# A change to a kernel

A Trainium2 kernel in raw Bass. Each change is traced through the code before it is run; then its result is given, and at the end why.

## The inputs

From the reference program:

~~~python
kernel_name = 'mk_recurrent_d1_jaxref_r8_9c4b99'
~~~

The reference program's inputs, by name, type and shape:

~~~text
L0_attn_u: float32 [2, 1024, 512]
L0_attn_Lambda_ri: float32 [64, 2]
L0_attn_p_ri: float32 [64, 2]
L0_attn_q_ri: float32 [64, 2]
L0_attn_Vc_ri: float32 [64, 64, 2]
L0_attn_Ct_ri: float32 [1, 64, 2]
L0_attn_Bp: float32 [64, 1]
L0_attn_D: float32 [1]
L0_attn_log_step: float32 [1]
L0_ffn_w1: float32 [1376, 512]
L0_ffn_w3: float32 [1376, 512]
L0_ffn_w2: float32 [512, 1376]
L0_ffn_lora_A1: float32 [16, 512]
L0_ffn_lora_B1: float32 [1376, 16]
L0_ffn_lora_A3: float32 [16, 512]
L0_ffn_lora_B3: float32 [1376, 16]
L0_ffn_lora_A2: float32 [16, 1376]
L0_ffn_lora_B2: float32 [512, 16]
~~~

## The kernel

This version passes the check below. Parts that the changes do not touch are left out, as marked.

~~~python
from contextlib import ExitStack
import numpy as np
import concourse.bass as bass
from concourse import mybir
ALU = mybir.AluOpType
ACT = mybir.ActivationFunctionType
F32 = mybir.dt.float32
F32R = mybir.dt.float32r
P = 128
D = 512
HID = 1376
R = 16
LORA_SCALE = 2.0
ROWS = 2048
NS = 64
BLK = 512
NBLK = ROWS // BLK
RT = BLK // P
DC = D // P
HT = (HID + P - 1) // P
EPS = 1e-5
COS, MASK, SIGN, MINUS_HALF, EULER, MINUS_ONE, EPSILON, EYE = 0, 4, 6, 7, 9, 10, 14, 16
MINUS_LOG_STEP, TWO_OVER_STEP, MINUS_RE, MINUS_IM = 0, 1, 2, 3
def hs(j):
    return min(P, HID - j * P)
PAIRED_FROM = 3
def group(t):
    if t < PAIRED_FROM:
        return t, hs(t)
    t0 = t - (t - PAIRED_FROM) % 2
    return t0, hs(t0) + hs(t0 + 1)
def group_end(t):
    return t if t < PAIRED_FROM else group(t)[0] + 1
def part_chunks(t):
    if t < PAIRED_FROM:
        return range(DC)
    h = t - group(t)[0]
    return range(h * DC // 2, (h + 1) * DC // 2)
def part_cols(t):
    return len(part_chunks(t)) * group(t)[1]
LINE = 256
def tile_units(t0):
    return -(-group(t0)[1] * 4 // LINE) * LINE // 4
def w13_starts():
    at, top = {}, 0
    for t0 in sorted({group(t)[0] for t in range(HT)}):
        for kind in (1, 3):
            at[kind, t0] = top
            top += 2 * DC * tile_units(t0) * 4
    return at, top
W13_AT, W13_BYTES = w13_starts()
PART_AT = [sum(part_cols(u) for u in range(t)) for t in range(HT)]
ST_COLS = 2 * D + HID
MV_COLS = 2 * HID + D
LORA_COLS = ST_COLS + MV_COLS
A_COL = {1: 0, 3: D, 2: 2 * D}
B_COL = {1: ST_COLS, 3: ST_COLS + HID, 2: ST_COLS + 2 * HID}
FIRST_COLS = {1: 2 * D, 3: 2 * D + 2 * P}
LORA_FIRST = 2 * D + 4 * P
LANES_ST, LANES_MV = ST_COLS * R // P, MV_COLS * R // P
STACK = ((1, 0), (0, 1), (0, 0))
STACK_STEP = P // R
FACTORS_BY_DVE = 832
PLAIN = {1: 1, 3: 1, 2: -1}
A_FIRST = {1: 0, 3: D}
FOLD_FIRST = [(1, 0), (3, 0), (1, 1), (3, 1)]
def folds(place, j):
    if j == 0 or j == HT - 1:
        return []
    if j == 1:
        return {"gate": [(2, 0), (1, 2)], "up": [(3, 2), (1, 3)], "down": [(2, 1), (3, 3)]}[place]
    if place == "down":
        return [(2, j)] if j < HT - 2 else [(2, HT - 2), (2, HT - 1)]
    return [(1 if place == "gate" else 3, j + 2)] if j < HT - 2 else []
FOLDS = FOLD_FIRST + [f for j in range(HT) for p in ("gate", "up", "down") for f in folds(p, j)]
FOLD_NO = {f: n for n, f in enumerate(FOLDS)}
POOL_LO = [(1, 3), (3, 3), (3, 4)]
DVE_LO = [f for f in FOLDS if f not in POOL_LO]
NORM_AT_FIRST = {(HT - 1, "up"): (0,), (HT - 1, "down"): (1,), "out": (2, 3)}
SPLIT_AT_FIRST = {(HT - 1, "down"): (0,), "out": (1, 2, 3)}
NORM_AT = {(5, "down"): (0,), (6, "down"): (1,), (7, "down"): (2,), (8, "down"): (3,), "out": ()}
SPLIT_AT = {(6, "down"): (0,), (7, "down"): (1,), (8, "down"): (2,), (9, "down"): (3,), "out": ()}
MOMENTS_AT_FIRST = {(4, "down"): (0,), (5, "down"): (1,), (6, "down"): (2, 3)}
MOMENTS_AT = {(r, "down"): (r,) for r in range(RT)}
RECIPROCAL_AT = [(2, "down"), (3, "down")]
KAPPA_AT, KROW_AT = (5, "gate"), (6, "down")
TOEPLITZ_AT = (8, "up")
def spare_uses():
    uses = [("fold", f) for f in FOLD_FIRST] + [("B",)]
    for j in range(HT):
        for place in ("gate", "up", "down"):
            uses += [("fold", f) for f in folds(place, j)]
            if (j, place) == KAPPA_AT:
                uses.append(("kappa",))
            if (j, place) == KROW_AT:
                uses.append(("krow",))
    return uses
# ... lines 98 to 105 left out
SPARE = spare_table()
# ... lines 107 to 111 left out
def s4_constants():
    L = D
    lane = np.arange(L // 2)
    mirror = np.where(lane == 0, L // 2, L - lane)
    l = np.concatenate([lane, mirror])
    half = np.pi * l / L
    trig = np.concatenate([np.sin(half), np.cos(half)])[None, :].astype(np.float32)
    cosc = np.cos(half).reshape(4, P).T
    mask = np.ones((P, 2))
    mask[0, 0] = 0.0
    sign = np.where(np.arange(P) < NS, 1.0, -1.0)[:, None]
    powers = np.tile([-0.5, -0.5, np.e, -1.0, -1.0, -1.0, -1.0, EPS, EPS], (P, 1))
    lanes = np.concatenate([cosc, mask, sign, powers, np.eye(P)], axis=1).astype(np.float32)
    t = np.arange(L // 2) + 0.5
    lc, ls = lane, np.where(lane == 0, L // 2, lane)
    cos_rows = np.cos(2 * np.pi * ((lc[:, None] * t[None, :]) % L) / L) / L
    sin_rows = -np.sin(2 * np.pi * ((ls[:, None] * t[None, :]) % L) / L) / L
    dft = np.concatenate([cos_rows, sin_rows]).reshape(4, P, L // 2).transpose(1, 0, 2).astype(np.float32)
    return trig, lanes, np.ascontiguousarray(dft)
def build(nc, x, xT, w1, w3, w2, lora, lora_st, lora_mv, s4_lanes, s4_vc, s4_bp, s4_scalars, trig, lanes, dft, outT):
    ctx = ExitStack()
    with ctx:
        base = (nc.sbuf_base + 63) // 64 * 64
        def at(name, shape, off, dt=F32):
            return nc.alloc_sbuf_tensor_at(name, shape, dt, offset=base + off)
        top = [0]
        def put(name, shape, dt=F32, line=32):
            off = (top[0] + line - 1) // line * line
            top[0] = off + int(np.prod(shape[1:])) * 4
            return at(name, shape, off, dt)
        w13 = put("w13", [P, W13_BYTES // 4], F32R, LINE)
        w2f_off = top[0]
        w2f = put("w2f", [P, HT, 2, D], F32R, LINE)
        xt_off = top[0]
        xt = put("xt", [P, 2, 2, DC, BLK], F32R, LINE)
        ghl = put("ghl", [P, 2, BLK], F32R, LINE)
        tzs = put("tzs", [P, 2, D], F32R, LINE)
        lora_off = top[0]
        lst = put("lora_stack", [P, LORA_COLS], F32R)
        xn_off = top[0]
# ... lines 152 to 176 left out
        top[0] = w2f_off + s4_tile * 2 * D * 4
# ... lines 178 to 189 left out
        gate = at("gate", [P, 2, BLK], lora_off + DC * BLK * 4)
        rows_next = at("rows_next", [P, 2, D], lora_off + (DC + 2) * BLK * 4)
# ... lines 192 to 195 left out
        k_dram = nc.dram_tensor("k_scratch", [P, P + D], F32, kind="Internal")
        scales_dram = nc.dram_tensor("scales_scratch", [2, BLK], F32, kind="Internal")
        def bank(name):
            return ctx.enter_context(nc.psum_tensor(name, [P, BLK], F32))
        h1, h3 = bank("h1"), bank("h3")
        sp = [bank("spare0"), bank("spare1")]
        f = [bank(f"f{i}") for i in range(DC)]
        conv = [sp[0], sp[1], h3, h1]
        OUT_ORDER = (3, 2, 1, 0)
        def sem(name):
            return ctx.enter_context(nc.semaphore(name))
        x_in = [sem(f"x_in{i}") for i in range(RT)]
# ... lines 208 to 214 left out
        out_done, scales_stored, k_stored = sem("out_done"), sem("scales_stored"), sem("k_stored")
        stats_done, stats_seen, moments_ready = sem("stats_done"), sem("stats_seen"), sem("moments_ready")
        eps_added, rstd_ready, shift_step, shift_ready = map(sem, ("eps_added", "rstd_ready", "shift_step", "shift_ready"))
# ... lines 218 to 223 left out
        wlo_done, wlo_pool = sem("wlo_done"), sem("wlo_pool")
        spread_hi, spread_lo = sem("spread_hi"), sem("spread_lo")
        spare_free = [sem("spare_free0"), sem("spare_free1")]
        h1_ready, h3_ready, silu_done, g_done = map(sem, ("h1_ready", "h3_ready", "silu_done", "g_done"))
        ghi_done, glo_done, g_used = map(sem, ("ghi_done", "glo_done", "g_used"))
        g_cleared, table_loaded = sem("g_cleared"), sem("table_loaded")
        conv_ready, f_ready, gate_done, conv_used, res_done = map(
            sem, ("conv_ready", "f_ready", "gate_done", "conv_used", "res_done"))
        small_ready, den_ready, mag_ready, inv_ready, res_ready = map(
# ... lines 233 to 235 left out
        krow_ready, krow_copied, krow_done, tz_hi, tz_lo = map(
            sem, ("krow_ready", "krow_copied", "krow_done", "tz_hi", "tz_lo"))
        s4_step = sem("s4_step")
        pads_cleared = sem("pads_cleared")
        def w13_tile(kind, j, hl):
            t0 = group(j)[0]
            n = DC * tile_units(t0)
            s = W13_AT[kind, t0] // 4 + hl * n
            u = (j - t0) * P
            return w13[:, s:s + n].rearrange("p (c u) -> p c u", c=DC)[:, :, u:u + P]
        def folded(kind, j, hl):
            if kind == 2:
                return w2f[0:hs(j), j, hl, :]
            t0, units = group(j)
            n = DC * tile_units(t0)
            s = W13_AT[kind, t0] // 4 + hl * n
            chunks = part_chunks(j)
            return w13[:, s:s + n].rearrange("p (c u) -> p c u", c=DC)[:, chunks[0]:chunks[-1] + 1, 0:units]
        def raw_slot(kind, j):
            return (kind - 1) * 2 + j % 2
        def raw_tile(kind, j):
            s = raw_slot(kind, j)
            if kind == 2:
                return raw[0:hs(j), s, :]
            return raw[:, s, 0:part_cols(j)].rearrange("p (c u) -> p c u", u=group(j)[1])
        def fold_cols(kind, j):
            return D if kind == 2 else part_cols(j)
        def wait_split(eng, kind, j):
            if (kind, j) in POOL_LO:
                eng.wait_ge(wlo_pool, POOL_LO.index((kind, j)) + 1)
            else:
                eng.wait_ge(wlo_done, DVE_LO.index((kind, j)) + 1)
        def resid(par, c):
            return xres[:, bass.ds(par * half_res + c * BLK, BLK)]
        def row_tile(b, r):
            if isinstance(b, int) and b < 2:
                return (xn, rows_1)[b][:, r, :]
            return rows_next[:, r % 2, :]
        def wait_residual(eng, b):
            if isinstance(b, int) and b == 0:
                eng.wait_ge(res0_in, 16)
            else:
                eng.wait_ge(res_in, 16 * b)
        def wait_group(eng, kind, j):
            for t in range(group(j)[0], group_end(j) + 1):
                wait_split(eng, kind, t)
        block = ctx.enter_context(nc.Block())
        @block.sync
        def _(sync):
# ... lines 285 to 292 left out
            def store_scales(b):
                sync.wait_ge(shift_ready, b * (RT // 2))
                sync.dma_start(scales_dram[:, :].rearrange("k (p r) -> p k r", r=RT), scales[:, :, :]) \
                    .then_inc(scales_stored, 16)
            def spread_scales(b):
                sync.wait_ge(scales_stored, 16 * b)
                row = bass.AP(tensor=scales_dram, offset=0, ap=[[0, P], [BLK, 2], [1, BLK]])
                sync.dma_start(scale_rows[:, :, :], row).then_inc(scale_rows_in, 16)
# ... lines 301 to 310 left out
            def load_residual(b, par):
                dst = xres[:, bass.ds(par * half_res, DC * BLK)].rearrange("p (c r) -> p c r", c=DC)
                src = xT[:, :, bass.ds(b * BLK, BLK)]
                sync.dma_start(dst, src).then_inc(res0_in if isinstance(b, int) and b == 0 else res_in, 16)
            def store(b, par):
                for n, c in enumerate(OUT_ORDER):
                    sync.wait_ge(res_done, b * DC + n + 1)
                    sync.dma_start(outT[c * P:(c + 1) * P, bass.ds(b * BLK, BLK)], resid(par, c)).then_inc(out_done, 16)
            def load_tile(r):
                sync.dma_start(xn[:, r, :], x[r * P:(r + 1) * P, :]).then_inc(x_in[r], 16)
# ... lines 321 to 365 left out
            with sync.Fori(1, NBLK - 1) as b:
                load_rows(b + 1, 0)
                sync.wait_ge(out_done, b * (DC * 16))
                load_residual(b + 1, (b + 1) % 2)
                load_rows(b + 1, 1)
                store_scales(b + 1)
                spread_scales(b + 1)
                store(b, b % 2)
            store(NBLK - 1, (NBLK - 1) % 2)
            sync.wait_ge(out_done, NBLK * DC * 16)
        @block.scalar
        def _(act):
            def fold_hi(kind, j):
                act.wait_ge(fold_added, FOLD_NO[kind, j] + 1)
                if (kind, j) == (1, rows_tile):
                    act.wait_ge(stats_done, 2 * RT)
                nc.scalar.copy(folded(kind, j, 0), raw_tile(kind, j)).then_inc(whi_done, 1)
            def rows_hi(r):
                act.wait_ge(xt_turned, r + 1)
                nc.scalar.copy(xt[:, 0, 0, :, r * P:(r + 1) * P],
                               f[r][:, :].rearrange("p (c u) -> p c u", c=DC)).then_inc(xhi_done, 1)
            def next_hi(b, c, par):
                act.wait_ge(normed, (b - 1) * DC + c + 1)
                nc.scalar.copy(xt[:, par, 0, c, :], xnt[:, par, 1, c, :]).then_inc(xhi_done, 1)
            def hidden(b, j):
                t = b * HT + j
                act.wait_ge(h1_ready, t + 1)
                if not (isinstance(b, int) and t == 0):
                    act.wait_ge(glo_done, t)
                nc.scalar.activation(g[:, :], h1[:, :], ACT.Silu).then_inc(silu_done, 1)
            def hidden_hi(b, j):
                t = b * HT + j
                act.wait_ge(g_done, t + 1)
                if j > 0:
                    act.wait_ge(g_used, b * (HT - 1) + j)
                elif not isinstance(b, int) or b > 0:
                    act.wait_ge(f_ready, b * DC)
                nc.scalar.copy(ghl[:, 0, :], g[:, :]).then_inc(ghi_done, 1)
            def rows_norm(r):
                act.wait_ge(first_shift, r + 1)
                nc.scalar.activation(xn[:, r, :], xn[:, r, :], ACT.Identity, bias=scales[:, 1, r:r + 1],
                                     scale=scales[:, 0, r:r + 1]).then_inc(xn_ready, 1)
            def out_gate(b):
                for n, c in enumerate(OUT_ORDER):
                    e = b * DC + n
                    act.wait_ge(f_ready, e + 1)
                    if n >= 2 or not isinstance(b, int) or b > 0:
                        act.wait_ge(res_done, e - 1)
                    nc.scalar.activation(gate[:, n % 2, :], f[c][:, :], ACT.Silu).then_inc(gate_done, 1)
            def body(b, par_next, first, last):
                norm_at = NORM_AT_FIRST if first else NORM_AT
                for j in range(HT):
                    for place in ("gate", "up", "down"):
                        if place == "gate" and not (first and j == 0):
                            hidden(b, j)
                        if first:
                            for kind, t in folds(place, j):
                                fold_hi(kind, t)
                        if place == "up":
                            hidden_hi(b, j)
                        for c in () if last else norm_at.get((j, place), ()):
                            next_hi(b + 1, c, par_next)
                        if first and (j, place) == (1, "gate"):
                            act.wait_ge(trig_in, 16)
                            act.wait_ge(small_ready, 1)
                            for out, trig_row, n in ((den_re, 1, MINUS_RE), (den_im, 1, MINUS_IM), (res, 0, TWO_OVER_STEP)):
                                nc.scalar.activation(out[:, :], trig_sb[:, trig_row, :], ACT.Identity,
                                                     scale=small[:, n:n + 1]).then_inc(den_ready, 1)
                        if first and (j, place) == KAPPA_AT:
                            act.wait_ge(kappa_ready, 1)
                            nc.scalar.copy(kap[:, :, :], sp[SPARE[("kappa",)][0]][:, 0:32].rearrange("p (c k) -> p c k", c=4)) \
                                .then_inc(kappa_copied, 1)
                            act.wait_ge(kappa_copied, 1)
                            act.sem_inc(spare_free[SPARE[("kappa",)][0]], 1)
                        if first and (j, place) == KROW_AT:
                            act.wait_ge(krow_ready, 1)
                            nc.scalar.copy(even_odd[:, :, :],
                                           sp[SPARE[("krow",)][0]][:, :].rearrange("p (a t) -> p a t", a=2)) \
                                .then_inc(krow_copied, 1)
                            act.wait_ge(krow_copied, 1)
                            act.sem_inc(spare_free[SPARE[("krow",)][0]], 1)
                        if first and (j, place) == TOEPLITZ_AT:
                            act.wait_ge(tz_in, 16)
                            nc.scalar.copy(tzs[:, 0, :], tz[:, :]).then_inc(tz_hi, 1)
                for c in () if last else norm_at["out"]:
                    next_hi(b + 1, c, par_next)
                out_gate(b)
            for r in (1, 2):
                act.dma_start(xn[:, r, :], x[r * P:(r + 1) * P, :]).then_inc(x_in[r], 16)
            act.wait_ge(g_cleared, 1)
            nc.scalar.activation(g[:, P:P + 1], g[:, 0:1], ACT.Silu).then_inc(table_loaded, 1)
            nc.scalar.copy(lst[:, ST_COLS:LORA_COLS], g[:, 0:1].to_broadcast([P, MV_COLS])).then_inc(stack_cleared, 1)
            rows_norm(0)
            rows_norm(1)
# ... lines 460 to 481 left out
        def _(dve):
            def fold_add(kind, j):
# ... lines 484 to 491 left out
                nc.vector.scalar_tensor_tensor(out=rt, in0=low,
                                               scalar=LORA_SCALE, in1=rt, op0=ALU.mult, op1=ALU.add) \
                    .then_inc(fold_added, 1)
                dve.wait_ge(fold_added, n + 1)
                dve.sem_inc(spare_free[bk], 1)
            def fold_lo(kind, j):
                if (kind, j) in POOL_LO:
                    return
                dve.wait_ge(whi_done, FOLD_NO[kind, j] + 1)
                nc.vector.tensor_tensor(folded(kind, j, 1), raw_tile(kind, j), folded(kind, j, 0).bitcast(F32),
                                        ALU.subtract).then_inc(wlo_done, 1)
            def rows_moments(b, r):
                i = b * RT + r
                if isinstance(b, int) and b == 0:
                    dve.wait_ge(x_in[r], 16)
                else:
                    dve.wait_ge(rows_in[r // 2], 16 * b)
                nc.vector.bn_stats(stats[:, r % 2, :], row_tile(b, r)).then_inc(stats_done, 1)
                dve.wait_ge(stats_done, i + 1)
                dve.sem_inc(stats_seen, 1)
                nc.vector.bn_aggr(moments[:, r, :], stats[:, r % 2, :]).then_inc(moments_ready, 1)
            def rows_first(r):
                rows_moments(0, r)
                dve.wait_ge(moments_ready, r + 1)
                nc.vector.tensor_scalar(scales[:, 0, r:r + 1], moments[:, r, 1:2], EPS, None, ALU.add).then_inc(first_eps, 1)
# ... lines 517 to 522 left out
            def next_shift(b, c, par):
                dve.wait_ge(scaled, (b - 1) * DC + c + 1)
                part = xnt[:, par, 1, c, :]
                nc.vector.tensor_tensor(part, part, scale_rows[:, 1, :], ALU.add).then_inc(normed, 1)
            def next_lo(b, c, par):
                dve.wait_ge(xhi_done, b * DC + c + 1)
                nc.vector.tensor_tensor(xt[:, par, 1, c, :], xnt[:, par, 1, c, :],
                                        xt[:, par, 0, c, :].bitcast(F32), ALU.subtract).then_inc(xlo_done, 1)
            def hidden_mul(b, j):
                t = b * HT + j
                dve.wait_ge(silu_done, t + 1)
                dve.wait_ge(h3_ready, t + 1)
                nc.vector.tensor_tensor(g[:, :], g[:, :], h3[:, :], ALU.mult).then_inc(g_done, 1)
            def hidden_lo(b, j):
                t = b * HT + j
                dve.wait_ge(ghi_done, t + 1)
                nc.vector.tensor_tensor(ghl[:, 1, :], g[:, :], ghl[:, 0, :].bitcast(F32),
                                        ALU.subtract).then_inc(glo_done, 1)
            def out_sum(b, par):
                for n, c in enumerate(OUT_ORDER):
                    e = b * DC + n
                    dve.wait_ge(gate_done, e + 1)
                    dve.wait_ge(conv_ready, e + 1)
                    nc.vector.tensor_tensor(gate[:, n % 2, :], gate[:, n % 2, :], conv[c][:, :], ALU.mult) \
                        .then_inc(conv_used, 1)
                    dve.wait_ge(conv_used, e + 1)
                    if c < 2:
                        dve.sem_inc(spare_free[c], 1)
                    wait_residual(dve, b)
                    nc.vector.tensor_tensor(resid(par, c), resid(par, c), gate[:, n % 2, :], ALU.add) \
                        .then_inc(res_done, 1)
            def body(b, par, par_next, first, last):
                norm_at = NORM_AT_FIRST if first else NORM_AT
                split_at = SPLIT_AT_FIRST if first else SPLIT_AT
                moments_at = MOMENTS_AT_FIRST if first else MOMENTS_AT
                late = []
                for j in range(HT):
                    for place in ("gate", "up", "down"):
                        if place == "up" and not (first and j == 0):
                            hidden_mul(b, j)
                        if first:
                            now = folds(place, j)
                            for f_ in late:
                                fold_lo(*f_)
                            for f_ in now:
                                fold_add(*f_)
                            for f_ in now[:-1]:
                                fold_lo(*f_)
                            late = now[-1:]
                        if place == "up":
                            hidden_lo(b, j)
                        if first and (j, place) in RECIPROCAL_AT:
                            n = RECIPROCAL_AT.index((j, place))
                            dve.wait_ge(mag_ready, 1)
                            part = mag[:, n * D // len(RECIPROCAL_AT):(n + 1) * D // len(RECIPROCAL_AT)]
                            nc.vector.reciprocal(part, part).then_inc(inv_ready, 1)
                        for c in () if last else norm_at.get((j, place), ()):
                            next_shift(b + 1, c, par_next)
                        for c in () if last else split_at.get((j, place), ()):
                            next_lo(b + 1, c, par_next)
                        for r in () if last else moments_at.get((j, place), ()):
                            rows_moments(b + 1, r)
                if not last:
                    for c in norm_at["out"]:
                        next_shift(b + 1, c, par_next)
                    for c in split_at["out"]:
                        next_lo(b + 1, c, par_next)
                out_sum(b, par)
            nc.vector.memset(lr[:, 0:FACTORS_BY_DVE], 0.0).then_inc(factors_dve, 1)
            rows_first(0)
            rows_first(1)
# ... lines 594 to 616 left out
        def _(pe):
            def take(b, use, first):
                bk, n = spare(b, use, first)
                if not isinstance(n, int) or n > 0:
                    pe.wait_ge(spare_free[bk], n)
                return sp[bk]
            def fold(kind, j):
                bankt = take(0, ("fold", (kind, j)), True)
                plain = j <= PLAIN[kind]
                a, bc = (A_FIRST[kind], FIRST_COLS[kind]) if plain else (A_COL[kind], B_COL[kind])
                fac = lr if plain else lst
                if (kind, j) == FOLDS[len(FOLD_FIRST)]:
                    pe.wait_ge(stack_in, 2 * len(STACK) * 16)
                if kind == 2:
                    mm = pe.matmul(bankt[0:hs(j), :], fac[:, a + j * P:a + j * P + hs(j)], fac[:, bc:bc + D],
                                   start=True, stop=True)
                else:
                    t0, units = group(j)
                    for n, c in enumerate(part_chunks(j)):
                        mm = pe.matmul(bankt[:, n * units:(n + 1) * units], fac[:, a + c * P:a + (c + 1) * P],
                                       fac[:, bc + t0 * P:bc + t0 * P + units], start=True, stop=True)
                mm.then_inc(fold_ready, 1)
# ... lines 639 to 643 left out
            def three(out, w, m, start, stop):
                pe.matmul(out, w[1], m[0], start=start, stop=False)
                pe.matmul(out, w[0], m[1], start=False, stop=False)
                return pe.matmul(out, w[0], m[0], start=False, stop=stop)
            def hidden(b, par, j, kind, out, rows=slice(0, BLK)):
                for c in range(DC):
                    if j == 0 and kind == 1 and not (isinstance(b, int) and b == 0):
                        pe.wait_ge(xlo_done, b * DC + c + 1)
                    mm = three(out[:, rows], [w13_tile(kind, j, hl)[:, c, :] for hl in (0, 1)],
                               [xt[:, par, hl, c, rows] for hl in (0, 1)], c == 0, c == DC - 1)
                return mm
            def keep_busy(n):
                for _ in range(n):
                    pe.matmul(h1[:, 0:P], g[:, 0:P], g[:, 0:P], start=True, stop=True)
            def start():
# ... lines 659 to 688 left out
            def down_wait(b, j):
                t = b * HT + j
                pe.wait_ge(ghi_done, t + 1)
                pe.wait_ge(glo_done, t + 1)
                if j == 0 and (not isinstance(b, int) or b > 0):
                    pe.wait_ge(gate_done, b * DC)
            def down_chunk(j, c):
                return three(f[c][:, :], [w2f[:, j, hl, c * P:(c + 1) * P] for hl in (0, 1)],
                             [ghl[:, hl, :] for hl in (0, 1)], j == 0, j == HT - 1)
            def down(b, j):
                down_wait(b, j)
                for c in range(DC):
                    mm = down_chunk(j, c)
                mm.then_inc(g_used, 1)
            def convolve(b, par, c_out, first):
                t = b * HT + HT
                if c_out < 2:
                    out = take(b, ("conv", b, c_out), first)
                else:
                    pe.wait_ge((g_done, silu_done)[c_out - 2], t)
                    out = conv[c_out]
                for c in range(c_out + 1):
                    k = (c_out - c) * P
                    mm = three(out[:, :], [tzs[:, hl, k:k + P] for hl in (0, 1)],
                               [xt[:, par, hl, c, :] for hl in (0, 1)], c == 0, c == c_out)
                mm.then_inc(conv_ready, 1)
            def extras(j, place):
                for kind, t in folds(place, j):
                    fold(kind, t)
                if (j, place) == KAPPA_AT:
                    bankt = take(0, ("kappa",), True)
                    pe.wait_ge(res_ready, 2)
                    pe.wait_ge(v_ready, 1)
                    for c in range(4):
                        mm = pe.matmul(bankt[:, 8 * c:8 * c + 8], res[:, c * P:(c + 1) * P], vmat[:, :],
                                       start=True, stop=True)
                    mm.then_inc(kappa_ready, 1)
                if (j, place) == KROW_AT:
                    bankt = take(0, ("krow",), True)
                    pe.wait_ge(dft_in, 16)
                    pe.wait_ge(coef_ready, 2)
                    for c in range(4):
                        half = slice(c // 2 * (D // 2), (c // 2 + 1) * (D // 2))
                        mm = pe.matmul(bankt[:, half], coef[:, c:c + 1].to_broadcast([P, P]), dft_sb[:, c, :],
                                       start=(c % 2 == 0), stop=(c % 2 == 1))
                    mm.then_inc(krow_ready, 1)
            def body(b, par, first):
                if first:
                    start()
                for j in range(1 if first else 0, HT):
                    t = b * HT + j
                    if first:
                        wait_group(pe, 1, j)
                    if j > 0:
                        pe.wait_ge(silu_done, t)
                    else:
                        pe.wait_ge(conv_used, (b - 1) * DC + 1)
                    if first and j == HT - 1:
                        pe.wait_ge(pads_cleared, 3)
                    hidden(b, par, j, 1, h1).then_inc(h1_ready, 1)
                    if first:
                        extras(j, "gate")
                    if first:
                        wait_group(pe, 3, j)
                    if j > 0:
                        pe.wait_ge(g_done, t)
                    else:
                        pe.wait_ge(conv_used, (b - 1) * DC + 2)
                    hidden(b, par, j, 3, h3).then_inc(h3_ready, 1)
                    if first:
                        extras(j, "up")
                    if j > 0:
                        if first:
                            wait_split(pe, 2, j - 1)
                        down(b, j - 1)
                    if first:
                        extras(j, "down")
                if first:
                    pe.wait_ge(tz_lo, 1)
                    wait_split(pe, 2, HT - 1)
                for n, c in enumerate(OUT_ORDER):
                    if n < DC - 1:
                        convolve(b, par, c, first)
                    if n == 0:
                        down_wait(b, HT - 1)
                    down_chunk(HT - 1, c).then_inc(f_ready, 1)
                    if n == DC - 1:
                        convolve(b, par, c, first)
            body(0, 0, True)
            with pe.Fori(1, NBLK) as b:
                body(b, b % 2, False)
        @block.gpsimd
        def _(pool):
            steps = [0]
            def then(ins):
                steps[0] += 1
                ins.then_inc(s4_step, 1)
                pool.wait_ge(s4_step, steps[0])
            def ts(out, a, scalar, op):
                return nc.gpsimd.tensor_scalar(out, a, scalar, None, op)
            def tt(out, a, c, op):
                return nc.gpsimd.tensor_tensor(out, a, c, op)
            def rows_rstd(b, r):
                two, n = slice(r, r + 2), (b - 1) * (RT // 2) + r // 2 + 1
                pool.wait_ge(moments_ready, b * RT + r + 2)
                tt(scales[:, 0, two], moments[:, two, 1], lane_c[:, EPSILON:EPSILON + 2], ALU.add).then_inc(eps_added, 1)
                pool.wait_ge(eps_added, n)
                tt(scales[:, 0, two], scales[:, 0, two], lane_c[:, MINUS_HALF:MINUS_HALF + 2], ALU.pow) \
                    .then_inc(rstd_ready, 1)
                pool.wait_ge(rstd_ready, n)
                tt(scales[:, 1, two], moments[:, two, 0], scales[:, 0, two], ALU.mult).then_inc(shift_step, 1)
                pool.wait_ge(shift_step, n)
                tt(scales[:, 1, two], scales[:, 1, two], lane_c[:, MINUS_ONE:MINUS_ONE + 2], ALU.mult) \
                    .then_inc(shift_ready, 1)
            def next_scale(b, par):
                pool.wait_ge(scale_rows_in, 16 * b)
                pool.wait_ge(res_in, 16 * b)
                for c in range(DC):
                    tt(xnt[:, par, 1, c, :], resid(par, c), scale_rows[:, 0, :], ALU.mult).then_inc(scaled, 1)
# ... lines 808 to 902 left out
            pool.dma_start(tz[:, :], shifted).then_inc(tz_in, 16)
            pool.wait_ge(xn_ready, RT)
            rows_rstd(1, 0)
            pool.wait_ge(tz_hi, 1)
            tt(tzs[:, 1, :], tz[:, :], tzs[:, 0, :].bitcast(F32), ALU.subtract).then_inc(tz_lo, 1)
            rows_rstd(1, 2)
            t0, units = group(HT - 1)
            for kind in (1, 3):
                s, n = W13_AT[kind, t0] // 4, 2 * DC * tile_units(t0)
                pad = w13[:, s:s + n].rearrange("p (q u) -> p q u", q=2 * DC)[:, :, units:2 * P]
                nc.gpsimd.memset(pad.bitcast(F32), 0.0).then_inc(pads_cleared, 1)
                pool.wait_ge(pads_cleared, kind // 2 + 1)
            nc.gpsimd.memset(w2f[hs(HT - 1):P, HT - 1, :, :].bitcast(F32), 0.0).then_inc(pads_cleared, 1)
            pool.wait_ge(pads_cleared, 3)
            pool.wait_ge(wlo_done, len(DVE_LO))
            next_scale(1, 1)
            with pool.Fori(1, NBLK - 1) as b:
                for r in range(0, RT, 2):
                    rows_rstd(b + 1, r)
                pool.wait_ge(conv_ready, b * DC)
                next_scale(b + 1, (b + 1) % 2)
def kernel(L0_attn_u, L0_attn_Lambda_ri, L0_attn_p_ri, L0_attn_q_ri, L0_attn_Vc_ri, L0_attn_Ct_ri, L0_attn_Bp,
# ... lines 925 to 931 left out
    def turned_tiles(w):
        wt = _np.asarray(w).T.reshape(DC, P, HID)
        parts = [wt[part_chunks(t)[0]:part_chunks(t)[-1] + 1, :, group(t)[0] * P:group(t)[0] * P + group(t)[1]]
                 for t in range(HT)]
        return _np.concatenate([p_.transpose(1, 0, 2).reshape(P, -1) for p_ in parts], axis=1)
# ... lines 937 to 948 left out
    bp = _np.concatenate([_np.concatenate([bp, no]), _np.concatenate([no, bp])], axis=1)
    a1, b1, a3, b3, a2, b2 = (_np.asarray(a) for a in (L0_ffn_lora_A1, L0_ffn_lora_B1, L0_ffn_lora_A3,
                                                      L0_ffn_lora_B3, L0_ffn_lora_A2, L0_ffn_lora_B2))
    lora_st = _np.concatenate([a1, a3, a2], axis=1)
    lora_mv = _np.concatenate([b1.T, b3.T, b2.T], axis=1)
    trig, lanes, dft = s4_constants()
    arrays = {
        "x": c(x), "xT": c(x.T.reshape(DC, P, ROWS).transpose(1, 0, 2)),
        "w1": c(turned_tiles(L0_ffn_w1)), "w3": c(turned_tiles(L0_ffn_w3)), "w2": c(_np.asarray(L0_ffn_w2).T),
        "lora": _np.concatenate([a1, a3, b1.T[:, :2 * P], b3.T[:, :2 * P]], axis=1),
        "lora_st": lora_st.reshape(P, LANES_ST),
        "lora_mv": lora_mv.reshape(P, LANES_MV),
# ... lines 961 to 965 left out
    args = [nc.dram_tensor(f"{k}_dram", a.shape, _mybir.dt.from_np(a.dtype), kind="ExternalInput").ap()
            for k, a in arrays.items()]
    args.append(nc.dram_tensor("outT_dram", (D, ROWS), F32, kind="ExternalOutput").ap())
# ... lines 969 to 972 left out
~~~

## The check

Each version is built for the chip and then run in the instruction-level simulator with its race detector on. The run must end, and the outputs must be finite and agree with the reference within bounds. A version can fail by a data race, a semaphore race, a deadlock, NaN or inf, wrong values, a read of memory that it has not written, or a refusal by the build. The simulator fills memory that was never written with NaN and refuses most reads of bytes that still belong to an earlier tile.

## Change 1, to the kernel above

~~~diff
--- before.py
+++ after.py
@@ -41,9 +41,24 @@
 LINE = 256
 def tile_units(t0):
     return -(-group(t0)[1] * 4 // LINE) * LINE // 4
+JOINT = HT - 2
+LAST = HID - (HT - 1) * P
+APART = P // 2
+SHARED = LAST - APART
+JOINT_COLS = 2 * group(JOINT)[1]
+JOINT_HI = {1: 0, 3: P + LAST}
+JOINT_GATE, JOINT_LAST, JOINT_UP = (0, 2 * P + 2 * P), (P, 3 * P + 2 * P), (2 * P, 4 * P + 2 * P)
+JOINT_APART = 3 * P
+def up_units():
+    tail = np.arange(JOINT * P, HID)
+    return np.concatenate([np.arange(JOINT * P), tail[P + APART:], tail[:P], tail[P:P + APART]])
 def w13_starts():
     at, top = {}, 0
     for t0 in sorted({group(t)[0] for t in range(HT)}):
+        if t0 == JOINT:
+            at[1, t0] = top
+            top += DC * 2 * JOINT_COLS * 4
+            continue
         for kind in (1, 3):
             at[kind, t0] = top
             top += 2 * DC * tile_units(t0) * 4
@@ -68,7 +83,9 @@
     if j == 0 or j == HT - 1:
         return []
     if j == 1:
-        return {"gate": [(2, 0), (1, 2)], "up": [(3, 2), (1, 3)], "down": [(2, 1), (3, 3)]}[place]
+        return {"gate": [(2, 0), (1, 2)], "up": [(3, 2), (1, 3)], "down": [(2, 1)]}[place]
+    if j == 2:
+        return {"gate": [(1, 4)], "up": [(3, 3), (3, 4)], "down": [(2, 2)]}[place]
     if place == "down":
         return [(2, j)] if j < HT - 2 else [(2, HT - 2), (2, HT - 1)]
     return [(1 if place == "gate" else 3, j + 2)] if j < HT - 2 else []
@@ -84,7 +101,7 @@
 MOMENTS_AT = {(r, "down"): (r,) for r in range(RT)}
 RECIPROCAL_AT = [(2, "down"), (3, "down")]
 KAPPA_AT, KROW_AT = (5, "gate"), (6, "down")
-TOEPLITZ_AT = (8, "up")
+TOEPLITZ_AT = (9, "up")
 def spare_uses():
     uses = [("fold", f) for f in FOLD_FIRST] + [("B",)]
     for j in range(HT):
@@ -145,6 +162,7 @@
         xt_off = top[0]
         xt = put("xt", [P, 2, 2, DC, BLK], F32R, LINE)
         ghl = put("ghl", [P, 2, BLK], F32R, LINE)
+        ups = put("ups", [LAST, BLK])
         tzs = put("tzs", [P, 2, D], F32R, LINE)
         lora_off = top[0]
         lst = put("lora_stack", [P, LORA_COLS], F32R)
@@ -201,7 +219,9 @@
         sp = [bank("spare0"), bank("spare1")]
         f = [bank(f"f{i}") for i in range(DC)]
         conv = [sp[0], sp[1], h3, h1]
-        OUT_ORDER = (3, 2, 1, 0)
+        OUT_ORDER, LAST_ORDER = (3, 2, 1, 0), (3, 0, 1, 2)
+        HALVES = (slice(0, BLK // 2), slice(BLK // 2, BLK))
+        last_halves = (conv[LAST_ORDER[3]], f[LAST_ORDER[0]])
         def sem(name):
             return ctx.enter_context(nc.semaphore(name))
         x_in = [sem(f"x_in{i}") for i in range(RT)]
@@ -226,6 +246,7 @@
         spare_free = [sem("spare_free0"), sem("spare_free1")]
         h1_ready, h3_ready, silu_done, g_done = map(sem, ("h1_ready", "h3_ready", "silu_done", "g_done"))
         ghi_done, glo_done, g_used = map(sem, ("ghi_done", "glo_done", "g_used"))
+        shared_moved, apart_moved, ups_added = sem("shared_moved"), sem("apart_moved"), sem("ups_added")
         g_cleared, table_loaded = sem("g_cleared"), sem("table_loaded")
         conv_ready, f_ready, gate_done, conv_used, res_done = map(
             sem, ("conv_ready", "f_ready", "gate_done", "conv_used", "res_done"))
@@ -237,8 +258,19 @@
             sem, ("krow_ready", "krow_copied", "krow_done", "tz_hi", "tz_lo"))
         s4_step = sem("s4_step")
         pads_cleared = sem("pads_cleared")
+        joint = w13[:, W13_AT[1, JOINT] // 4:W13_BYTES // 4].rearrange("p (c u) -> p c u", c=DC)
+        def joint_lows(j):
+            c0, c1 = part_chunks(j)[0], part_chunks(j)[-1] + 1
+            n = SHARED + P
+            return [(joint[:, c0:c1, JOINT_LAST[1] + LAST:JOINT_LAST[1] + LAST + n], slice(0, n),
+                     joint[:, c0:c1, JOINT_HI[3]:JOINT_HI[3] + n]),
+                    (joint[:, c0:c1, JOINT_APART + APART:JOINT_APART + P], slice(n, n + APART),
+                     joint[:, c0:c1, JOINT_APART:JOINT_APART + APART])]
         def w13_tile(kind, j, hl):
             t0 = group(j)[0]
+            if t0 == JOINT:
+                s = (JOINT_GATE if kind == 1 else JOINT_UP)[hl]
+                return joint[:, :, s:s + P]
             n = DC * tile_units(t0)
             s = W13_AT[kind, t0] // 4 + hl * n
             u = (j - t0) * P
@@ -247,9 +279,12 @@
             if kind == 2:
                 return w2f[0:hs(j), j, hl, :]
             t0, units = group(j)
+            chunks = part_chunks(j)
+            if t0 == JOINT:
+                s = JOINT_HI[kind] if hl == 0 else JOINT_GATE[1]
+                return joint[:, chunks[0]:chunks[-1] + 1, s:s + units]
             n = DC * tile_units(t0)
             s = W13_AT[kind, t0] // 4 + hl * n
-            chunks = part_chunks(j)
             return w13[:, s:s + n].rearrange("p (c u) -> p c u", c=DC)[:, chunks[0]:chunks[-1] + 1, 0:units]
         def raw_slot(kind, j):
             return (kind - 1) * 2 + j % 2
@@ -267,6 +302,8 @@
                 eng.wait_ge(wlo_done, DVE_LO.index((kind, j)) + 1)
         def resid(par, c):
             return xres[:, bass.ds(par * half_res + c * BLK, BLK)]
+        def gate_last(n):
+            return gate[:, n, :] if n < 2 else rows_next[:, n - 2, :]
         def row_tile(b, r):
             if isinstance(b, int) and b < 2:
                 return (xn, rows_1)[b][:, r, :]
@@ -371,8 +408,13 @@
                 store_scales(b + 1)
                 spread_scales(b + 1)
                 store(b, b % 2)
-            store(NBLK - 1, (NBLK - 1) % 2)
-            sync.wait_ge(out_done, NBLK * DC * 16)
+            b, par = NBLK - 1, (NBLK - 1) % 2
+            parts = [(c, slice(0, BLK)) for c in LAST_ORDER[:3]] + [(LAST_ORDER[3], cols) for cols in HALVES]
+            for i, (c, cols) in enumerate(parts):
+                sync.wait_ge(res_done, b * DC + i + 1)
+                sync.dma_start(outT[c * P:(c + 1) * P, b * BLK + cols.start:b * BLK + cols.stop], resid(par, c)[:, cols]) \
+                    .then_inc(out_done, 16)
+            sync.wait_ge(out_done, (NBLK * DC + 1) * 16)
         @block.scalar
         def _(act):
             def fold_hi(kind, j):
@@ -392,9 +434,20 @@
                 act.wait_ge(h1_ready, t + 1)
                 if not (isinstance(b, int) and t == 0):
                     act.wait_ge(glo_done, t)
+                if j == HT - 1:
+                    nc.scalar.activation(g[0:LAST, :], h1[0:LAST, :], ACT.Silu).then_inc(silu_done, 1)
+                    if not isinstance(b, int) or b > 0:
+                        act.wait_ge(g_done, b * HT)
+                    nc.scalar.copy(ups[APART:LAST, :], h1[LAST:P, :]).then_inc(shared_moved, 1)
+                    return
                 nc.scalar.activation(g[:, :], h1[:, :], ACT.Silu).then_inc(silu_done, 1)
+            def move_apart(b):
+                act.wait_ge(h3_ready, b * HT + HT)
+                nc.scalar.copy(ups[0:APART, :], h3[APART:P, :]).then_inc(apart_moved, 1)
             def hidden_hi(b, j):
                 t = b * HT + j
+                if j == HT - 1:
+                    move_apart(b)
                 act.wait_ge(g_done, t + 1)
                 if j > 0:
                     act.wait_ge(g_used, b * (HT - 1) + j)
@@ -405,6 +458,11 @@
                 act.wait_ge(first_shift, r + 1)
                 nc.scalar.activation(xn[:, r, :], xn[:, r, :], ACT.Identity, bias=scales[:, 1, r:r + 1],
                                      scale=scales[:, 0, r:r + 1]).then_inc(xn_ready, 1)
+            def last_gate(b):
+                act.wait_ge(res_done, b * DC)
+                for n, c in enumerate(LAST_ORDER):
+                    act.wait_ge(f_ready, b * DC + n + 1)
+                    nc.scalar.activation(gate_last(n), f[c][:, :], ACT.Silu).then_inc(gate_done, 1)
             def out_gate(b):
                 for n, c in enumerate(OUT_ORDER):
                     e = b * DC + n
@@ -449,7 +507,10 @@
                             nc.scalar.copy(tzs[:, 0, :], tz[:, :]).then_inc(tz_hi, 1)
                 for c in () if last else norm_at["out"]:
                     next_hi(b + 1, c, par_next)
-                out_gate(b)
+                if last:
+                    last_gate(b)
+                else:
+                    out_gate(b)
             for r in (1, 2):
                 act.dma_start(xn[:, r, :], x[r * P:(r + 1) * P, :]).then_inc(x_in[r], 16)
             act.wait_ge(g_cleared, 1)
@@ -498,6 +559,11 @@
                 if (kind, j) in POOL_LO:
                     return
                 dve.wait_ge(whi_done, FOLD_NO[kind, j] + 1)
+                if kind == 3 and j >= JOINT:
+                    for part, (low, units, high) in enumerate(joint_lows(j)):
+                        ins = nc.vector.tensor_tensor(low, raw_tile(kind, j)[:, :, units], high.bitcast(F32), ALU.subtract)
+                    ins.then_inc(wlo_done, 1)
+                    return
                 nc.vector.tensor_tensor(folded(kind, j, 1), raw_tile(kind, j), folded(kind, j, 0).bitcast(F32),
                                         ALU.subtract).then_inc(wlo_done, 1)
             def rows_moments(b, r):
@@ -532,12 +598,31 @@
                 t = b * HT + j
                 dve.wait_ge(silu_done, t + 1)
                 dve.wait_ge(h3_ready, t + 1)
+                if j == HT - 1:
+                    dve.wait_ge(shared_moved, b + 1)
+                    dve.wait_ge(apart_moved, b + 1)
+                    nc.vector.tensor_tensor(ups[0:APART, :], ups[0:APART, :], h3[0:APART, :], ALU.add).then_inc(ups_added, 1)
+                    dve.wait_ge(ups_added, b + 1)
+                    nc.vector.tensor_tensor(g[0:LAST, :], g[0:LAST, :], ups[:, :], ALU.mult).then_inc(g_done, 1)
+                    return
                 nc.vector.tensor_tensor(g[:, :], g[:, :], h3[:, :], ALU.mult).then_inc(g_done, 1)
             def hidden_lo(b, j):
                 t = b * HT + j
                 dve.wait_ge(ghi_done, t + 1)
                 nc.vector.tensor_tensor(ghl[:, 1, :], g[:, :], ghl[:, 0, :].bitcast(F32),
                                         ALU.subtract).then_inc(glo_done, 1)
+            def last_sum(b, par):
+                steps = [(n, conv[c], slice(0, BLK)) for n, c in enumerate(LAST_ORDER[:3])]
+                steps += [(3, out, cols) for out, cols in zip(last_halves, HALVES)]
+                wait_residual(dve, b)
+                for i, (n, out, cols) in enumerate(steps):
+                    part = gate_last(n)[:, cols]
+                    dve.wait_ge(gate_done, b * DC + n + 1)
+                    dve.wait_ge(conv_ready, b * DC + i + 1)
+                    nc.vector.tensor_tensor(part, part, out[:, cols], ALU.mult).then_inc(conv_used, 1)
+                    dve.wait_ge(conv_used, b * DC + i + 1)
+                    sum_ = resid(par, LAST_ORDER[n])[:, cols]
+                    nc.vector.tensor_tensor(sum_, sum_, part, ALU.add).then_inc(res_done, 1)
             def out_sum(b, par):
                 for n, c in enumerate(OUT_ORDER):
                     e = b * DC + n
@@ -587,7 +672,10 @@
                         next_shift(b + 1, c, par_next)
                     for c in split_at["out"]:
                         next_lo(b + 1, c, par_next)
-                out_sum(b, par)
+                if last:
+                    last_sum(b, par)
+                else:
+                    out_sum(b, par)
             nc.vector.memset(lr[:, 0:FACTORS_BY_DVE], 0.0).then_inc(factors_dve, 1)
             rows_first(0)
             rows_first(1)
@@ -652,6 +740,17 @@
                     mm = three(out[:, rows], [w13_tile(kind, j, hl)[:, c, :] for hl in (0, 1)],
                                [xt[:, par, hl, c, rows] for hl in (0, 1)], c == 0, c == DC - 1)
                 return mm
+            def hidden_last(b, par):
+                for c in range(DC):
+                    mm = three(h1[:, :], [joint[:, c, s:s + P] for s in JOINT_LAST],
+                               [xt[:, par, hl, c, :] for hl in (0, 1)], c == 0, c == DC - 1)
+                mm.then_inc(h1_ready, 1)
+            def hidden_apart(b, par):
+                for c in range(DC):
+                    for hl in (1, 0):
+                        mm = pe.matmul(h3[:, :], joint[:, c, JOINT_APART:JOINT_APART + P], xt[:, par, hl, c, :],
+                                       start=(c == 0 and hl == 1), stop=(c == DC - 1 and hl == 0))
+                mm.then_inc(h3_ready, 1)
             def keep_busy(n):
                 for _ in range(n):
                     pe.matmul(h1[:, 0:P], g[:, 0:P], g[:, 0:P], start=True, stop=True)
@@ -705,6 +804,8 @@
                 if c_out < 2:
                     out = take(b, ("conv", b, c_out), first)
                 else:
+                    if c_out == 3:
+                        pe.wait_ge(shared_moved, b + 1)
                     pe.wait_ge((g_done, silu_done)[c_out - 2], t)
                     out = conv[c_out]
                 for c in range(c_out + 1):
@@ -712,6 +813,15 @@
                     mm = three(out[:, :], [tzs[:, hl, k:k + P] for hl in (0, 1)],
                                [xt[:, par, hl, c, :] for hl in (0, 1)], c == 0, c == c_out)
                 mm.then_inc(conv_ready, 1)
+            def convolve_halves(b, par, c_out):
+                pe.wait_ge(g_done, b * HT + HT)
+                pe.wait_ge(gate_done, b * DC + 1)
+                for out, cols in zip(last_halves, HALVES):
+                    for c in range(c_out + 1):
+                        s = (c_out - c) * P
+                        mm = three(out[:, cols], [tzs[:, hl, s:s + P] for hl in (0, 1)],
+                                   [xt[:, par, hl, c, cols] for hl in (0, 1)], c == 0, c == c_out)
+                    mm.then_inc(conv_ready, 1)
             def extras(j, place):
                 for kind, t in folds(place, j):
                     fold(kind, t)
@@ -732,7 +842,7 @@
                         mm = pe.matmul(bankt[:, half], coef[:, c:c + 1].to_broadcast([P, P]), dft_sb[:, c, :],
                                        start=(c % 2 == 0), stop=(c % 2 == 1))
                     mm.then_inc(krow_ready, 1)
-            def body(b, par, first):
+            def body(b, par, first, last):
                 if first:
                     start()
                 for j in range(1 if first else 0, HT):
@@ -743,9 +853,10 @@
                         pe.wait_ge(silu_done, t)
                     else:
                         pe.wait_ge(conv_used, (b - 1) * DC + 1)
-                    if first and j == HT - 1:
-                        pe.wait_ge(pads_cleared, 3)
-                    hidden(b, par, j, 1, h1).then_inc(h1_ready, 1)
+                    if j == HT - 1:
+                        hidden_last(b, par)
+                    else:
+                        hidden(b, par, j, 1, h1).then_inc(h1_ready, 1)
                     if first:
                         extras(j, "gate")
                     if first:
@@ -754,7 +865,10 @@
                         pe.wait_ge(g_done, t)
                     else:
                         pe.wait_ge(conv_used, (b - 1) * DC + 2)
-                    hidden(b, par, j, 3, h3).then_inc(h3_ready, 1)
+                    if j == HT - 1:
+                        hidden_apart(b, par)
+                    else:
+                        hidden(b, par, j, 3, h3).then_inc(h3_ready, 1)
                     if first:
                         extras(j, "up")
                     if j > 0:
@@ -766,6 +880,16 @@
                 if first:
                     pe.wait_ge(tz_lo, 1)
                     wait_split(pe, 2, HT - 1)
+                    pe.wait_ge(pads_cleared, 1)
+                if last:
+                    convolve(b, par, LAST_ORDER[0], first)
+                    down_wait(b, HT - 1)
+                    for c in LAST_ORDER:
+                        down_chunk(HT - 1, c).then_inc(f_ready, 1)
+                    for c in LAST_ORDER[1:3]:
+                        convolve(b, par, c, first)
+                    convolve_halves(b, par, LAST_ORDER[3])
+                    return
                 for n, c in enumerate(OUT_ORDER):
                     if n < DC - 1:
                         convolve(b, par, c, first)
@@ -774,9 +898,10 @@
                     down_chunk(HT - 1, c).then_inc(f_ready, 1)
                     if n == DC - 1:
                         convolve(b, par, c, first)
-            body(0, 0, True)
-            with pe.Fori(1, NBLK) as b:
-                body(b, b % 2, False)
+            body(0, 0, True, False)
+            with pe.Fori(1, NBLK - 1) as b:
+                body(b, b % 2, False, False)
+            body(NBLK - 1, (NBLK - 1) % 2, False, True)
         @block.gpsimd
         def _(pool):
             steps = [0]
@@ -903,17 +1028,13 @@
             pool.dma_start(tz[:, :], shifted).then_inc(tz_in, 16)
             pool.wait_ge(xn_ready, RT)
             rows_rstd(1, 0)
+            rows_rstd(1, 2)
             pool.wait_ge(tz_hi, 1)
             tt(tzs[:, 1, :], tz[:, :], tzs[:, 0, :].bitcast(F32), ALU.subtract).then_inc(tz_lo, 1)
-            rows_rstd(1, 2)
-            t0, units = group(HT - 1)
-            for kind in (1, 3):
-                s, n = W13_AT[kind, t0] // 4, 2 * DC * tile_units(t0)
-                pad = w13[:, s:s + n].rearrange("p (q u) -> p q u", q=2 * DC)[:, :, units:2 * P]
-                nc.gpsimd.memset(pad.bitcast(F32), 0.0).then_inc(pads_cleared, 1)
-                pool.wait_ge(pads_cleared, kind // 2 + 1)
+            pool.wait_ge(tz_lo, 1)
+            pool.wait_ge(shift_ready, RT)
             nc.gpsimd.memset(w2f[hs(HT - 1):P, HT - 1, :, :].bitcast(F32), 0.0).then_inc(pads_cleared, 1)
-            pool.wait_ge(pads_cleared, 3)
+            pool.wait_ge(pads_cleared, 1)
             pool.wait_ge(wlo_done, len(DVE_LO))
             next_scale(1, 1)
             with pool.Fori(1, NBLK - 1) as b:
@@ -949,12 +1070,13 @@
     bp = _np.concatenate([_np.concatenate([bp, no]), _np.concatenate([no, bp])], axis=1)
     a1, b1, a3, b3, a2, b2 = (_np.asarray(a) for a in (L0_ffn_lora_A1, L0_ffn_lora_B1, L0_ffn_lora_A3,
                                                       L0_ffn_lora_B3, L0_ffn_lora_A2, L0_ffn_lora_B2))
+    up = up_units()
     lora_st = _np.concatenate([a1, a3, a2], axis=1)
-    lora_mv = _np.concatenate([b1.T, b3.T, b2.T], axis=1)
+    lora_mv = _np.concatenate([b1.T, b3.T[:, up], b2.T], axis=1)
     trig, lanes, dft = s4_constants()
     arrays = {
         "x": c(x), "xT": c(x.T.reshape(DC, P, ROWS).transpose(1, 0, 2)),
-        "w1": c(turned_tiles(L0_ffn_w1)), "w3": c(turned_tiles(L0_ffn_w3)), "w2": c(_np.asarray(L0_ffn_w2).T),
+        "w1": c(turned_tiles(L0_ffn_w1)), "w3": c(turned_tiles(_np.asarray(L0_ffn_w3)[up])), "w2": c(_np.asarray(L0_ffn_w2).T),
         "lora": _np.concatenate([a1, a3, b1.T[:, :2 * P], b3.T[:, :2 * P]], axis=1),
         "lora_st": lora_st.reshape(P, LANES_ST),
         "lora_mv": lora_mv.reshape(P, LANES_MV),
~~~

### Trace

1. Hunks in order.
   - Constants: `JOINT`, `LAST`, `APART`, `SHARED`, `up_units`, and one `w13` region for tiles 9 and 10.
   - `folds`: (3,3) moves from j=1 to j=2. `TOEPLITZ_AT` goes to (9,"up").
   - New SBUF `ups`; `LAST_ORDER`, `HALVES`, `last_halves`; semaphores `shared_moved`, `apart_moved`, `ups_added`.
   - `joint`, `joint_lows`, `w13_tile`, `folded`, `gate_last`.
   - Sync: the last block's store goes in five parts.
   - ScalarE: split last tile, `move_apart`, `last_gate`.
   - VectorE: low parts through `joint_lows`, last-tile multiply, `last_sum`.
   - TensorE: `hidden_last`, `hidden_apart`, `convolve_halves`, the extra wait in `convolve`, `pads_cleared` 1, last body peeled.
   - GpSimd: `rows_rstd(1, 2)` moved up, `w13` pad memsets removed, waits on `tz_lo` and `shift_ready` added.
   - Host: the `w3` and `b3` units reordered by `up_units`.

2. Joint layout. HID=1376 and HT=11, so LAST=96, APART=64, SHARED=32, JOINT=9, with 224 units per kind. A chunk holds 2*448=896 columns.
   - High columns: gate 9 at 0..128, gate 10 at 128..224, then up units at 224..448. In `up_units` order these are shared 224..256, tile 9 256..384 and apart 384..448.
   - Low columns: apart 448..512, gate 512..736, then `JOINT_LAST[1] + LAST` = 736..896 for shared and tile 9.
   - `JOINT_LAST` reads 128..256 and 640..768; `JOINT_UP` reads 256..384 and 768..896; `JOINT_APART` reads 384..512.

   Does any tile read an unwritten column? The written ranges tile 0..896 without a gap, so the removed `w13` pad memsets have nothing left to clear.

3. Space. The joint region is 4*896*4 = 14336 bytes, against 2*8192 = 16384 before. The 2048 saved equals `ups` at 512*4 = 2048. `lora_off` and `tzs` keep their offsets. What aliases `w13`, `w2f` and `xt` is in left-out lines, so nothing is claimed there.

4. Last tile arithmetic. `h1[0:96]` is the gate and `h1[96:128]` the shared up units, copied to `ups[64:96]`. `hidden_apart` runs hi|lo weights against both x parts, so `h3[0:64]` plus `h3[64:128]` is the whole product for 64 units. The starts 96, 64 and 0 are quadrant starts. `g[96:128]` keeps tile 9's finite product and meets `w2f` rows 96..128, which the remaining memset zeroes. The sums come out right.

5. Is `ups` overwritten while VectorE still reads it? Block b waits `act.wait_ge(g_done, b * HT)`, which counts the previous block's last multiply. `move_apart` follows on the same queue. VectorE waits `shared_moved` and `apart_moved` before touching `ups`, then `ups_added` before the multiply. That pair is ordered.

6. PSUM banks. Bank `h1` is rewritten by conv 3, which waits `shared_moved` b+1 and `silu_done`. Bank `h3` is rewritten by conv 2, which waits `g_done`; that multiply comes after both readers of `h3`. ScalarE's and VectorE's reads of `h3` are kept apart by `apart_moved`. The Trainium skill says that any two engines in one bank and quadrant at once collide, and these waits prevent it.

7. Fold order. (1,4) comes at (2,"gate"), (3,3) and (3,4) at (2,"up"); tile 3 first needs them at j=3 through `wait_group`. `POOL_LO` order (1,3), (3,3), (3,4) still agrees with FOLDS order. The raw loads follow lines left out.

8. GpSimd tail, run by hand. `rows_rstd(1, 0)` has n=(1-1)*2+0+1=1 and needs `moments_ready` 6. `rows_rstd(1, 2)` has n=2 and needs `moments_ready` 8, which VectorE reaches at (6,"down") through `MOMENTS_AT_FIRST`. Then `tz_hi` 1 arrives from ScalarE at (9,"up"), which waits only `tz_in` and its usual work. `tz_lo` is incremented and waited on. So far GpSimd advances.

9. The next line is `pool.wait_ge(shift_ready, RT)`, with RT = BLK // P = 4. What is the count? Each `rows_rstd` call issues one final `tt(...)` with `.then_inc(shift_ready, 1)`, whatever its width of two columns. Two calls have run, so the count is 2.

10. Can something else supply the other two? The remaining printed `rows_rstd` calls are inside `pool.Fori(1, NBLK - 1)`, later on this same GpSimd stream and so behind the wait. Might block 0's statistics, partly in left-out lines, also increment it? Among their printed semaphores are `first_eps` and `first_shift`; ScalarE's `rows_norm` waits `first_shift`. `store_scales(b)` waits `shift_ready` at `b * (RT // 2)`: 2 for block 1, 4 for block 2, 6 for block 3, exactly two increments per block starting at block 1. Extra increments from block 0 would let `store_scales(1)` pass before the block 1 scales exist, which the passing version cannot contain. The count therefore stays at 2 against a wait for 4.

11. Consequence. The memset that follows never issues, so `pads_cleared` stays 0 and TensorE stops at `pe.wait_ge(pads_cleared, 1)` after its last `down(b, j - 1)`. `next_scale(1, 1)` never issues either, so `scaled` stays 0. VectorE stops in `next_shift(1, 0, ...)` at (10,"up") and ScalarE in `next_hi` at `normed`. Sync waits for outputs that never arrive. No engine can free GpSimd.

12. Remaining places, briefly.
    - `last_sum` gives `conv_used` and `res_done` five increments. Sync waits up to b*DC+5 and stores five parts, matching `(NBLK * DC + 1) * 16`.
    - `convolve_halves` writes half of `conv[2]` (`h3`) and half of `f[3]`. It waits `gate_done` b*DC+1, which covers the ScalarE read of `f[3]`.
    - `last_gate` writes `rows_next` only after `res_done` b*DC, past the last row statistics.

13. Weighing. The data layout, the bank hand-offs and the last-block counts hold on the printed lines; the aliasing lines are unseen. The wait for `shift_ready` at 4 with only 2 increments possible stops GpSimd on every schedule, in block 0, before any output is stored. The forecast is that the run hangs.

Verdict before the run: it deadlocks (chance of passing: 4 in 100).

### Result

The version deadlocked.

~~~text
DeadlockException: Deadlock detected!
simulate(): machine quiescent with 20 timeline(s) still parked — deadlock:
  core 0 I-1150: parked on SemWait { wait: SyncWait { sync_type: semaphore, id: 143, ant_name: Some("scaled"), wait_mode: sem_ge_imm, wait_value: Some(1), wait_reg: None }, receive_overhead_ns: 7 }
  core 0 I-189: parked on SemWait { wait: SyncWait { sync_type: semaphore, id: 172, ant_name: Some("res_done"), wait_mode: sem_ge_imm, wait_value: Some(1), wait_reg: None }, receive_overhead_ns: 0 }
  core 0 I-2182: parked on SemWait { wait: SyncWait { sync_type: semaphore, id: 190, ant_name: Some("pads_cleared"), wait_mode: sem_ge_imm, wait_value: Some(1), wait_reg: None }, receive_overhead_ns: 12 }
  core 0 I-3504: parked on SemWait { wait: SyncWait { sync_type: semaphore, id: 134, ant_name: Some("shift_ready"), wait_mode: sem_ge_imm, wait_value: Some(4), wait_reg: None }, receive_overhead_ns: 35 }
[cut]
~~~

## Trying a fix

Steps 8 to 11 already found this fault. The printed message parks one timeline on "shift_ready" at 4, the added `pool.wait_ge(shift_ready, RT)`; those on "scaled" 1, "pads_cleared" 1 and "res_done" 1 sit behind it. The listing is cut. A repair must wait for `RT // 2` increments.

~~~diff
--- before.py
+++ after.py
@@ -1033,5 +1033,5 @@
             tt(tzs[:, 1, :], tz[:, :], tzs[:, 0, :].bitcast(F32), ALU.subtract).then_inc(tz_lo, 1)
             pool.wait_ge(tz_lo, 1)
-            pool.wait_ge(shift_ready, RT)
+            pool.wait_ge(shift_ready, RT // 2)
             nc.gpsimd.memset(w2f[hs(HT - 1):P, HT - 1, :, :].bitcast(F32), 0.0).then_inc(pads_cleared, 1)
             pool.wait_ge(pads_cleared, 1)
~~~

The two calls `rows_rstd(1, 0)` and `rows_rstd(1, 2)` supply exactly two increments, so GpSimd reaches the memset and `next_scale(1, 1)`. The later increments come after the wait on the same stream. No storage is added. The remaining risk is a fault hidden so far: the left-out aliasing, or the peeled last block. The printed counts there agree, so a pass is likely. Chance of passing: 88 in 100.

The patched version passed the check.

The pass confirms that `shift_ready` reaches 2 at this wait and that no second fault stood behind it in the simulator; the patched version was not run on a chip. The patch cures the fault: the count it asks for is the one that the two calls supply. The try's "must wait for `RT // 2` increments" is stricter than this deadlock requires: two increments come before the wait, so any count up to 2 ends it, and 2 is the count that covers both calls. GpSimd still waits for both before the memset, and nothing of the change is given up. The printed lines show no other place to mend.

## Why change 1 failed

A wait is met only if enough increments can come before it. The rule comes from the code, where the last operation of each `rows_rstd` call adds one for two columns.

The starting kernel had no such wait between its `rows_rstd` calls for block 1 and `next_scale(1, 1)`, and its `store_scales` already counted by `b * (RT // 2)`.

A chip run would be harmed too (not run): the Trainium skill's page on debugging hangs lists an unsatisfiable semaphore wait as a usual cause of a hang.

The trace in hindsight. The forecast was right. Step 9 decided it by counting one increment per call, and step 10 ruled out later suppliers.

Step 10 rested partly on left-out lines, inferring from `store_scales` that block 0 adds nothing to `shift_ready`. The parked wait shows that the count never reached 4, and the pass at `RT // 2` shows that it reaches 2; that is enough for the deadlock. The ScalarE stop at `normed` in step 11 is not in the printed part of the message.

Step 3 left the aliasing open and step 7 the raw loads; the patched version, which differs from the failing one only in this wait, shows no fault there in the simulator.

To carry over. When a wait is added on a semaphore that a helper increments, count the increments that can come before it on every stream: here one per call over two columns, so `RT // 2` per block, not one per row tile.
